# Startup rework: a full-depth weight buffer, the first two pairs' block-diagonal weights built on two engines, an earlier mix of pair 1, and renumbered selection semaphores

A Trainium2 kernel in raw Bass, reviewed for correctness before it was run.

## The reference

~~~python
import numpy as np
import jax
import jax.numpy as jnp
def _softmax(x, axis=-1):
    return jax.nn.softmax(x, axis=axis)
def _gelu(x):
    return jax.nn.gelu(x, approximate=True)
def _silu(x):
    return jax.nn.silu(x)
def _sigmoid(x):
    return jax.nn.sigmoid(x)
def _layernorm(x, axis=-1, eps=1e-05):
    m = jnp.mean(x, axis=axis, keepdims=True)
    v = jnp.var(x, axis=axis, keepdims=True)
    return (x - m) / jnp.sqrt(v + eps)
def _scatter_add(tgt, idx, src, axis=0):
    return tgt.at[idx].add(src)
def _segment_sum(src, seg, n):
    return jax.ops.segment_sum(src, seg, n)
kernel_name = 'mk_adaln_ffn_d1_seqx_r4_e3015e'
def setup_inputs(seed: int=0):
    np.random.seed(seed)
    _w = jnp.asarray
    def _rec_inputs():
        import jax
        import jax.numpy as jnp
        _rk = jax.random.key(seed)
        x = -7.109e-05 + 0.9999 * jax.random.normal(jax.random.fold_in(_rk, 1), (64, 64, 1024), jnp.float32)
        _lenS = 64 - jax.random.randint(jax.random.fold_in(_rk, 7), (64,), 0, max(1, 64 // 4) + 1, jnp.int32)
        _lenS2 = 64 - jax.random.randint(jax.random.fold_in(_rk, 8), (64,), 0, max(1, 64 // 4) + 1, jnp.int32)
        itok_B_0_15 = jax.random.randint(jax.random.fold_in(_rk, 11), (64,), 0, 16, jnp.int32)
        return (x, itok_B_0_15)
    x, itok_B_0_15 = _rec_inputs()
    def _L0_cond_setup():
        import jax, jax.numpy as jnp
        import numpy as np
        NUM_CONDITIONS = 16
        IN_CH = 64
        OUT_CH = 64
        B = 64
        T = 1024
        key = jax.random.key(seed)
        k_x, k_w, k_c = jax.random.split(key, 3)
        x = jax.random.normal(k_x, (B, IN_CH, T), dtype=jnp.float32)
        bound = float(np.sqrt(6.0 / IN_CH))
        weights = jax.random.uniform(k_w, (NUM_CONDITIONS, IN_CH, OUT_CH), dtype=jnp.float32, minval=-bound, maxval=bound)
        condition = jax.random.randint(k_c, (B,), 0, NUM_CONDITIONS, dtype=jnp.int64)
        return {'x': x, 'weights': weights, 'condition': condition}
    _L0_cond_all = _L0_cond_setup()
    _L0_cond_in = {k: v for k, v in _L0_cond_all.items() if k in ('weights',)}
    del _L0_cond_all
    def _L0_ffn_setup():
        import jax, jax.numpy as jnp
        import numpy as np
        B, S, D_IN, D_OUT = (2, 512, 1024, 1024)
        E, K, R = (8, 2, 16)
        SCALING = 32.0 / 16.0
        key = jax.random.key(seed)
        ks = jax.random.split(key, 6)
        x = jax.random.normal(ks[0], (B, S, D_IN), dtype=jnp.float32)
        gate_w = jax.random.normal(ks[1], (E, D_IN), dtype=jnp.float32) * 0.02
        base_w = jax.random.normal(ks[2], (D_OUT, D_IN), dtype=jnp.float32) * 0.02
        base_b = jax.random.normal(ks[3], (D_OUT,), dtype=jnp.float32) * 0.02
        lora_A = jax.random.normal(ks[4], (E, R, D_IN), dtype=jnp.float32) * 0.02
        lora_B = jax.random.normal(ks[5], (E, D_OUT, R), dtype=jnp.float32) * 0.02
        return {'x': x, 'gate_w': gate_w, 'base_w': base_w, 'base_b': base_b, 'lora_A': lora_A, 'lora_B': lora_B}
    _L0_ffn_all = _L0_ffn_setup()
    _L0_ffn_in = {k: v for k, v in _L0_ffn_all.items() if k in ('gate_w', 'base_w', 'base_b', 'lora_A', 'lora_B')}
    del _L0_ffn_all
    return {'x': x, 'itok_B_0_15': itok_B_0_15, 'L0_cond_weights': _L0_cond_in['weights'], 'L0_ffn_gate_w': _L0_ffn_in['gate_w'], 'L0_ffn_base_w': _L0_ffn_in['base_w'], 'L0_ffn_base_b': _L0_ffn_in['base_b'], 'L0_ffn_lora_A': _L0_ffn_in['lora_A'], 'L0_ffn_lora_B': _L0_ffn_in['lora_B']}
def reference(x, itok_B_0_15, L0_cond_weights, L0_ffn_gate_w, L0_ffn_base_w, L0_ffn_base_b, L0_ffn_lora_A, L0_ffn_lora_B):
    import jax
    import jax.numpy as jnp
    def _L0_cond_ref(x, weights, condition):
        import jax, jax.numpy as jnp
        import numpy as np
        NUM_CONDITIONS = 16
        IN_CH = 64
        OUT_CH = 64
        B = 64
        T = 1024
        W = weights[condition]
        return jnp.einsum('bct,bcd->bdt', x, W)
    def _L0_ffn_ref(x, gate_w, base_w, base_b, lora_A, lora_B):
        import jax, jax.numpy as jnp
        import numpy as np
        B, S, D_IN, D_OUT = (2, 512, 1024, 1024)
        E, K, R = (8, 2, 16)
        SCALING = 32.0 / 16.0
        gate_logits = jnp.einsum('bsd,ed->bse', x, gate_w)
        weights, selected = jax.lax.top_k(gate_logits, K)
        weights = jax.nn.softmax(weights.astype(jnp.float32), axis=2).astype(x.dtype)
        result = jnp.einsum('bsd,od->bso', x, base_w) + base_b
        w_full = jnp.sum(jax.nn.one_hot(selected, E, dtype=x.dtype) * weights[..., None], axis=2)
        low = jnp.einsum('bsd,erd->ebsr', x, lora_A)
        lora_out = jnp.einsum('ebsr,eor,bse->bso', low, lora_B, w_full)
        result = result + SCALING * lora_out
        return result
    x = x + _L0_ffn_ref(_L0_cond_ref(x, L0_cond_weights, itok_B_0_15), L0_ffn_gate_w, L0_ffn_base_w, L0_ffn_base_b, L0_ffn_lora_A, L0_ffn_lora_B)
    return x
_drawn_inputs = setup_inputs
def setup_inputs(seed=0):
    import zlib
    import numpy as np
    out = dict(_drawn_inputs(seed))
    spreads = {}
    factors = {'L0_ffn_base_b': 4.057}
    for name, (base, spread) in spreads.items():
        noise = np.random.default_rng([zlib.crc32(name.encode()), seed]).standard_normal(out[name].shape)
        drawn = base * np.exp(spread * noise) if base else spread * noise
        out[name] = jnp.asarray(drawn.astype(out[name].dtype))
    for name, factor in factors.items():
        out[name] = (out[name] * factor).astype(out[name].dtype)
    return out
~~~

## The kernel before

This version passed the check below.

~~~python
from contextlib import ExitStack
import concourse.bass as bass
from concourse import mybir
ALU = mybir.AluOpType
ACT = mybir.ActivationFunctionType
F32 = mybir.dt.float32
F32R = mybir.dt.float32r
I32 = mybir.dt.int32
U32 = mybir.dt.uint32
AX_X = mybir.AxisListType.X
P = 128
TOP_K = 2
SCALING = 32.0 / 16.0
def adaln_ffn_kernel(
    nc: bass.Bass,
    x: bass.AP,
    condition: bass.AP,
    cond_w: bass.AP,
    proj_w: bass.AP,
    lora_b: bass.AP,
    base_b: bass.AP,
    out: bass.AP,
):
    B, CH, T = x.shape
    O = out.shape[2]
    ER = lora_b.shape[0]
    N = proj_w.shape[1]
    NE = N - O - ER
    RANK = ER // NE
    KT = T // P
    CONDITIONS = cond_w.shape[1] // CH
    PAIRS = B * CH // P
    HALF_K = KT // 2
    SQ = 32
    QUARTERS = P // SQ
    TQ = T // QUARTERS
    assert 2 * CH == P and ER == P and T == 2 * 512 and PAIRS % 4 == 0 and O % 8 == 0
    BW = (N + 2) // 3 + (N + 2) // 3 % 2
    BANKS = [(0, BW), (BW, 2 * BW), (2 * BW, N)]
    TAIL = O - 2 * BW
    RANKS = (TAIL, TAIL + ER)
    GATES = (TAIL + ER, TAIL + ER + NE)
    STAGES = 4
    x_pairs = x.rearrange("(n two) c t -> n (two c) t", two=2)
    w_blocks = proj_w.rearrange("(p k) n -> k p n", k=KT)
    out_pairs = out.rearrange("(n two) c o -> n (two c) o", two=2)
    with ExitStack() as ctx:
        def sb(name, shape, dt):
            return ctx.enter_context(nc.sbuf_tensor(name, shape, dt))
        def sem(name):
            return ctx.enter_context(nc.semaphore(name))
        w_raw = sb("w_raw", [P, STAGES, N], F32)
        w_hi = sb("w_hi", [P, KT, N], F32R)
        w_lo = sb("w_lo", [P, KT, N], F32R)
        lb_raw = sb("lb_raw", [P, O], F32)
        lb_hi = sb("lb_hi", [P, O], F32R)
        lb_lo = sb("lb_lo", [P, O], F32R)
        bias = sb("bias", [P, O], F32)
        cw = sb("cw", [P, cond_w.shape[1]], F32)
        cw_parts = sb("cw_parts", [P, 2, cond_w.shape[1]], F32R)
        cond_sb = sb("cond_sb", [1, B], I32)
        ident = sb("ident", [P, P], F32)
        earlier = sb("earlier", [P, NE, NE], F32)
        x_sb = sb("x_sb", [P, 4, T], F32)
        x_parts = sb("x_parts", [P, 2, T], F32R)
        w_pair = sb("w_pair", [P, 2, P], F32)
        w_sel = sb("w_sel", [P, 2, 2, P], F32R)
        y_moved = sb("y_moved", [P, QUARTERS, TQ], F32)
        y_turned = sb("y_turned", [P, QUARTERS, KT, SQ], F32)
        y_hi = sb("y_hi", [P, 2, KT, P], F32R)
        y_lo = sb("y_lo", [P, 2, KT, P], F32R)
        res = sb("res", [P, 4, O], F32)
        logits_sb = sb("logits_sb", [P, NE], F32)
        top = sb("top", [P, 1], F32)
        below = sb("below", [P, NE], F32)
        exps = sb("exps", [P, NE], F32)
        greater = sb("greater", [P, NE, NE], F32)
        ties = sb("ties", [P, NE, NE], F32)
        rank = sb("rank", [P, NE], F32)
        chosen = sb("chosen", [P, NE], F32)
        sum_exps = sb("sum_exps", [P, 1], F32)
        scale = sb("scale", [P, 1], F32)
        gate = sb("gate", [P, NE], F32)
        low = sb("low", [P, ER], F32)
        lowT_hi = sb("lowT_hi", [P, P], F32R)
        lowT_lo = sb("lowT_lo", [P, P], F32R)
        acc = ctx.enter_context(nc.psum_tensor("acc", [P, 2, 3, 512], F32))
        mixed = ctx.enter_context(nc.psum_tensor("mixed", [P, 2, 512], F32))
        cond_in = sem("cond_in")
        cw_in = sem("cw_in")
        w_in = [sem(f"w_in{i}") for i in range(STAGES)]
        lb_in = sem("lb_in")
        bias_in = sem("bias_in")
        w_hi_ready = sem("w_hi_ready")
        w_ready = sem("w_ready")
        lb_hi_ready = sem("lb_hi_ready")
        lb_ready = sem("lb_ready")
        w_zero = sem("w_zero")
        cw_hi_ready = sem("cw_hi_ready")
        cw_ready = sem("cw_ready")
        ident_zero = sem("ident_zero")
        consts_ready = sem("consts_ready")
        x_in = [sem(f"x_in{i}") for i in range(4)]
        stored = [sem(f"stored{i}") for i in range(4)]
        x_hi_ready = sem("x_hi_ready")
        x_split = sem("x_split")
        moved = sem("moved")
        turned = sem("turned")
        sel_ready = sem("sel_ready")
        mix_done = sem("mix_done")
        y_hi_ready = sem("y_hi_ready")
        y_ready = sem("y_ready")
        proj_done = sem("proj_done")
        logits_ready = sem("logits_ready")
        top_ready = sem("top_ready")
        below_ready = sem("below_ready")
        exp_ready = sem("exp_ready")
        compared = sem("compared")
        ties_ready = sem("ties_ready")
        ahead_ready = sem("ahead_ready")
        rank_ready = sem("rank_ready")
        chosen_ready = sem("chosen_ready")
        sum_exps_ready = sem("sum_exps_ready")
        scale_ready = sem("scale_ready")
        gate_ready = sem("gate_ready")
        low_ready = sem("low_ready")
        lowT_done = sem("lowT_done")
        lowT_hi_ready = sem("lowT_hi_ready")
        lowT_ready = sem("lowT_ready")
        lora_done = sem("lora_done")
        sum_ready = sem("sum_ready")
        res_ready = sem("res_ready")
        def turned_half(h):
            return y_turned[:, :, h * HALF_K:(h + 1) * HALF_K, :].rearrange("p g k m -> p k g m")
        block = ctx.enter_context(nc.Block())
        LOOPS = (PAIRS - 4) // 4
        @block.sync
        def _(sp):
            sp.dma_start(cond_sb[:, :], condition).then_inc(cond_in, 16)
            for half in range(2):
                sp.dma_start(cw[half * CH:(half + 1) * CH, :], cond_w).then_inc(cw_in, 16)
            def load_x(j, c):
                sp.dma_start(x_sb[:, c % 4, :], x_pairs[4 * j + c]).then_inc(x_in[c % 4], 16)
            load_x(0, 0)
            for k in range(KT):
                if k >= STAGES:
                    sp.wait_ge(w_hi_ready, k - STAGES + 1)
                    sp.wait_ge(w_ready, k - STAGES + 1)
                sp.dma_start(w_raw[:, k % STAGES, :], w_blocks[k]).then_inc(w_in[k % STAGES], 16)
                if k == 3:
                    load_x(0, 1)
            load_x(0, 2)
            sp.dma_start(bias[:, :], base_b.partition_broadcast(P)).then_inc(bias_in, 16)
            sp.dma_start(lb_raw[:, :], lora_b).then_inc(lb_in, 16)
            load_x(0, 3)
            def store(j, c):
                sp.wait_ge(res_ready, 4 * j + c + 1)
                sp.dma_start(out_pairs[4 * j + c], res[:, c % 4, :]).then_inc(stored[c % 4], 16)
            with sp.Fori(0, (PAIRS - 4) // 4) as j:
                for u in range(4):
                    sp.wait_ge(sum_ready, 4 * j + u + 3)
                    load_x(j, u + 4)
                    store(j, u)
            for n in range(PAIRS - 4, PAIRS - 1):
                store(0, n)
            last = PAIRS - 1
            sp.wait_ge(res_ready, PAIRS)
            sp.dma_start(out_pairs[last, :, 0:BW], res[:, last % 4, 0:BW]).then_inc(stored[last % 4], 16)
            sp.dma_start(out_pairs[last, :, 2 * BW:O], res[:, last % 4, 2 * BW:O]).then_inc(stored[last % 4], 16)
            sp.wait_ge(res_ready, PAIRS + 1)
            sp.dma_start(out_pairs[last, :, BW:2 * BW], res[:, last % 4, BW:2 * BW]).then_inc(stored[last % 4], 16)
            for i in range(4):
                sp.wait_ge(stored[i], 16 * (PAIRS // 4 + (2 if i == last % 4 else 0)))
        @block.gpsimd
        def _(pool):
            nc.gpsimd.memset(w_pair[:, :, :], 0.0).then_inc(w_zero, 1)
            nc.gpsimd.memset(w_sel[:, :, :, :].bitcast(F32), 0.0).then_inc(w_zero, 1)
            nc.gpsimd.memset(ident[:, :], 0.0).then_inc(ident_zero, 1)
            nc.gpsimd.memset(earlier[:, :, :], 0.0).then_inc(ident_zero, 1)
            pool.wait_ge(ident_zero, 2)
            for e in range(1, NE):
                nc.gpsimd.memset(earlier[:, e, 0:e], 1.0).then_inc(consts_ready, 1)
            nc.gpsimd.affine_select(out=ident[:, :], in_=ident[:, :], compare_op=ALU.not_equal, fill=1.0, base=0,
                                    pattern=[[-1, P]], channel_multiplier=1).then_inc(consts_ready, 1)
            def select(j, c):
                n = 4 * j + c
                whole = c < 2
                if c == 0:
                    pool.wait_ge(consts_ready, NE)
                elif c < 3:
                    pool.wait_ge(sel_ready, 2 * c)
                else:
                    pool.wait_ge(sum_ready, n)
                if c == 2:
                    pool.wait_ge(cw_ready, 1)
                if c >= 2:
                    pool.wait_ge(mix_done, 2 * n - 2)
                for b in range(2):
                    if b == 1:
                        pool.wait_ge(sel_ready, 2 * n + b)
                    half = slice(b * CH, (b + 1) * CH)
                    cond = pool.value_load(cond_sb[0:1, bass.ds(8 * j + 2 * c + b, 1)], min_val=0,
                                           max_val=CONDITIONS - 1)
                    if whole:
                        done = nc.gpsimd.tensor_copy(w_pair[half, c, half], cw[half, bass.ds(cond * CH, CH)])
                    else:
                        done = nc.gpsimd.tensor_copy(w_sel[half, c % 2, :, half],
                                                     cw_parts[half, :, bass.ds(cond * CH, CH)])
                    done.then_inc(sel_ready, 1)
            def add_bias(j, c):
                n = 4 * j + c
                if c >= 4:
                    pool.wait_ge(stored[c % 4], 16 * (j + c // 4))
                pool.wait_ge(x_in[c % 4], 16 * (j + c // 4 + 1))
                pool.wait_ge(sel_ready, 2 * n + 2 if c >= 3 else 6)
                nc.gpsimd.tensor_tensor(res[:, c % 4, :], x_sb[:, c % 4, :], bias[:, :], ALU.add).then_inc(sum_ready, 1)
            pool.wait_ge(cond_in, 16)
            pool.wait_ge(cw_in, 32)
            pool.wait_ge(w_zero, 2)
            select(0, 0)
            select(0, 1)
            pool.wait_ge(cw_hi_ready, 1)
            pool.wait_ge(sel_ready, 4)
            nc.gpsimd.tensor_tensor(cw_parts[:, 1, :], cw[:, :], cw_parts[:, 0, :].bitcast(F32), ALU.subtract) \
                .then_inc(cw_ready, 1)
            select(0, 2)
            pool.wait_ge(bias_in, 16)
            for n in range(3):
                add_bias(0, n)
            select(0, 3)
            add_bias(0, 3)
            with pool.Fori(0, (PAIRS - 4) // 4) as j:
                for u in (4, 5, 6, 7):
                    select(j, u)
                    add_bias(j, u)
        @block.scalar
        def _(act):
            def y_high(j, c, h):
                n = 4 * j + c
                if c >= 2:
                    act.wait_ge(proj_done, n - 1)
                    act.wait_ge(turned, 2 * (n - 2) + h + 1)
                    y = turned_half(h)
                else:
                    act.wait_ge(mix_done, 2 * n + h + 1)
                    y = mixed[:, h, :].rearrange("p (k m) -> p k m", m=P)
                high = y_hi[:, c % 2, h * HALF_K:(h + 1) * HALF_K, :]
                if c >= 2:
                    high = high.rearrange("p k (g m) -> p k g m", m=SQ)
                nc.scalar.copy(high, y).then_inc(y_hi_ready, 1)
            def move(j, c):
                n = 4 * j + c
                if c >= 3:
                    act.wait_ge(turned, 2 * (n - 3) + 2)
                for h in range(2):
                    act.wait_ge(mix_done, 2 * n + h + 1)
                    for q in (2 * h, 2 * h + 1):
                        for g in range(QUARTERS):
                            last = nc.scalar.copy(y_moved[q * SQ:(q + 1) * SQ, g, :],
                                                  mixed[g * SQ:(g + 1) * SQ, h, q % 2 * TQ:(q % 2 + 1) * TQ])
                    last.then_inc(moved, 1)
            def x_high(j, c):
                n = 4 * j + c
                act.wait_ge(x_in[c % 4], 16 * (j + c // 4 + 1))
                if c >= 3:
                    act.wait_ge(mix_done, 2 * n)
                nc.scalar.copy(x_parts[:, 0, :], x_sb[:, c % 4, :]).then_inc(x_hi_ready, 1)
            def gate_exp(j, c):
                act.wait_ge(below_ready, 4 * j + c + 1)
                nc.scalar.activation(exps[:, :], below[:, :], ACT.Exp).then_inc(exp_ready, 1)
            def lowT_high(j, c):
                act.wait_ge(lowT_done, 4 * j + c + 1)
                if c >= 1:
                    act.wait_ge(lora_done, 4 * j + c)
                nc.scalar.copy(lowT_hi[:, :], mixed[:, 0, 0:P]).then_inc(lowT_hi_ready, 1)
            for k in range(KT):
                if k == 0:
                    y_high(0, 0, 0)
                if k == 1:
                    y_high(0, 0, 1)
                act.wait_ge(w_in[k % STAGES], 16 * (k // STAGES + 1))
                nc.scalar.copy(w_hi[:, k, :], w_raw[:, k % STAGES, :]).then_inc(w_hi_ready, 1)
                if k == 2:
                    act.wait_ge(cw_in, 32)
                    nc.scalar.copy(cw_parts[:, 0, :], cw[:, :]).then_inc(cw_hi_ready, 1)
            y_high(0, 1, 0)
            y_high(0, 1, 1)
            x_high(0, 2)
            act.wait_ge(lb_in, 16)
            nc.scalar.copy(lb_hi[:, :], lb_raw[:, :]).then_inc(lb_hi_ready, 1)
            def step(j, c, split=True, ahead=True):
                gate_exp(j, c - 1)
                if ahead:
                    move(j, c + 1)
                lowT_high(j, c - 1)
                if ahead:
                    y_high(j, c + 1, 0)
                    y_high(j, c + 1, 1)
                if split:
                    x_high(j, c + 2)
            step(0, 1)
            with act.Fori(0, LOOPS) as j:
                for u in (2, 3, 4, 5):
                    step(j, u)
            step(0, PAIRS - 2, split=False)
            step(0, PAIRS - 1, split=False, ahead=False)
            gate_exp(0, PAIRS - 1)
            lowT_high(0, PAIRS - 1)
        @block.vector
        def _(dve):
            def y_low(j, c, h):
                dve.wait_ge(y_hi_ready, 2 * (4 * j + c) + h + 1)
                ks = slice(h * HALF_K, (h + 1) * HALF_K)
                y = turned_half(h) if c >= 2 else mixed[:, h, :].rearrange("p (k m) -> p k m", m=P)
                high = y_hi[:, c % 2, ks, :].bitcast(F32)
                low_part = y_lo[:, c % 2, ks, :]
                if c >= 2:
                    high = high.rearrange("p k (g m) -> p k g m", m=SQ)
                    low_part = low_part.rearrange("p k (g m) -> p k g m", m=SQ)
                nc.vector.tensor_tensor(low_part, y, high, ALU.subtract).then_inc(y_ready, 1)
            def turn(j, c):
                dve.wait_ge(moved, 2 * (4 * j + c - 2) + 2)
                squares = y_moved[:, :, :].rearrange("p g (a k) -> p g k a", k=KT)
                for h in range(2):
                    ks = slice(h * HALF_K, (h + 1) * HALF_K)
                    nc.vector.transpose(y_turned[:, :, ks, :], squares[:, :, ks, :]).then_inc(turned, 1)
            def x_low(j, c):
                dve.wait_ge(x_hi_ready, 4 * j + c - 1)
                nc.vector.tensor_tensor(x_parts[:, 1, :], x_sb[:, c % 4, :], x_parts[:, 0, :].bitcast(F32),
                                        ALU.subtract).then_inc(x_split, 1)
            def gating(j, c):
                n = 4 * j + c + 1
                logits = logits_sb[:, :]
                here = logits.unsqueeze(2).broadcast_to([P, NE, NE])
                other = logits.unsqueeze(1).broadcast_to([P, NE, NE])
                dve.wait_ge(proj_done, n)
                nc.vector.tensor_copy(logits_sb[:, :], acc[:, c % 2, 2, GATES[0]:GATES[1]]).then_inc(logits_ready, 1)
                dve.wait_ge(logits_ready, n)
                nc.vector.reduce_max(top[:, :], logits, AX_X).then_inc(top_ready, 1)
                nc.vector.tensor_tensor(ties[:, :, :], other, here, ALU.is_equal).then_inc(compared, 1)
                dve.wait_ge(top_ready, n)
                nc.vector.tensor_scalar(below[:, :], logits, top[:, :], None, ALU.subtract).then_inc(below_ready, 1)
                nc.vector.tensor_tensor(greater[:, :, :], other, here, ALU.is_gt).then_inc(compared, 1)
                dve.wait_ge(compared, 2 * n)
                nc.vector.tensor_tensor(ties[:, :, :], ties[:, :, :], earlier[:, :, :], ALU.mult) \
                    .then_inc(ties_ready, 1)
                dve.wait_ge(ties_ready, n)
                nc.vector.tensor_tensor(greater[:, :, :], greater[:, :, :], ties[:, :, :], ALU.add) \
                    .then_inc(ahead_ready, 1)
                dve.wait_ge(ahead_ready, n)
                nc.vector.reduce_sum(rank[:, :], greater[:, :, :], AX_X).then_inc(rank_ready, 1)
                dve.wait_ge(rank_ready, n)
                dve.wait_ge(exp_ready, n)
                nc.vector.scalar_tensor_tensor(out=chosen[:, :], in0=rank[:, :], scalar=float(TOP_K), in1=exps[:, :],
                                               op0=ALU.is_lt, op1=ALU.mult).then_inc(chosen_ready, 1)
                dve.wait_ge(chosen_ready, n)
                nc.vector.reduce_sum(sum_exps[:, :], chosen[:, :], AX_X).then_inc(sum_exps_ready, 1)
                dve.wait_ge(sum_exps_ready, n)
                nc.vector.reciprocal(scale[:, :], sum_exps[:, :]).then_inc(scale_ready, 1)
                dve.wait_ge(scale_ready, n)
                nc.vector.tensor_scalar(gate[:, :], chosen[:, :], scale[:, :], SCALING, ALU.mult, ALU.mult) \
                    .then_inc(gate_ready, 1)
                dve.wait_ge(gate_ready, n)
                if c >= 1:
                    dve.wait_ge(lowT_done, n - 1)
                nc.vector.tensor_tensor(low[:, :].rearrange("p (e r) -> p e r", r=RANK),
                                        acc[:, c % 2, 2, RANKS[0]:RANKS[1]].rearrange("p (e r) -> p e r", r=RANK),
                                        gate[:, :].unsqueeze(2).broadcast_to([P, NE, RANK]), ALU.mult) \
                    .then_inc(low_ready, 1)
            def lowT_low(j, c):
                n = 4 * j + c + 1
                dve.wait_ge(lowT_hi_ready, n)
                nc.vector.tensor_tensor(lowT_lo[:, :], mixed[:, 0, 0:P], lowT_hi[:, :].bitcast(F32), ALU.subtract) \
                    .then_inc(lowT_ready, 1)
            def finish(j, c):
                n = 4 * j + c + 1
                dve.wait_ge(lora_done, n)
                dve.wait_ge(sum_ready, n)
                add_bank(c, slice(0, 2))
                add_bank(c, 2).then_inc(res_ready, 1)
            def add_bank(c, b):
                if type(b) is slice:
                    part = res[:, c % 4, 0:2 * BW].rearrange("p (b m) -> p b m", b=2)
                    return nc.vector.tensor_tensor(part, acc[:, c % 2, b, 0:BW], part, ALU.add)
                lo, hi = BANKS[b][0], min(BANKS[b][1], O)
                part = res[:, c % 4, lo:hi]
                return nc.vector.tensor_tensor(part, acc[:, c % 2, b, 0:hi - lo], part, ALU.add)
            for k in range(KT):
                if k == 0:
                    y_low(0, 0, 0)
                if k == 1:
                    y_low(0, 0, 1)
                dve.wait_ge(w_hi_ready, k + 1)
                nc.vector.tensor_tensor(w_lo[:, k, :], w_raw[:, k % STAGES, :], w_hi[:, k, :].bitcast(F32),
                                        ALU.subtract).then_inc(w_ready, 1)
            y_low(0, 1, 0)
            y_low(0, 1, 1)
            x_low(0, 2)
            dve.wait_ge(lb_hi_ready, 1)
            nc.vector.tensor_tensor(lb_lo[:, :], lb_raw[:, :], lb_hi[:, :].bitcast(F32), ALU.subtract) \
                .then_inc(lb_ready, 1)
            dve.wait_ge(consts_ready, NE)
            def step(j, c, split=True, ahead=True):
                gating(j, c - 1)
                if ahead:
                    turn(j, c + 1)
                lowT_low(j, c - 1)
                if ahead:
                    y_low(j, c + 1, 0)
                    y_low(j, c + 1, 1)
                finish(j, c - 1)
                if split:
                    x_low(j, c + 2)
            step(0, 1)
            with dve.Fori(0, LOOPS) as j:
                for u in (2, 3, 4, 5):
                    step(j, u)
            step(0, PAIRS - 2, split=False)
            step(0, PAIRS - 1, split=False, ahead=False)
            gating(0, PAIRS - 1)
            lowT_low(0, PAIRS - 1)
            dve.wait_ge(lora_done, PAIRS)
            dve.wait_ge(sum_ready, PAIRS)
            add_bank(PAIRS - 1, 2)
            add_bank(PAIRS - 1, 0).then_inc(res_ready, 1)
            dve.wait_ge(lora_done, PAIRS + 1)
            add_bank(PAIRS - 1, 1).then_inc(res_ready, 1)
        @block.tensor
        def _(pe):
            PRODUCTS = [(y_hi, w_hi), (y_hi, w_lo), (y_lo, w_hi)]
            def project(c, k, b, product):
                y_part, w_part = PRODUCTS[product]
                lo, hi = BANKS[b]
                return nc.tensor.matmul(acc[:, c % 2, b, 0:hi - lo], y_part[:, c % 2, k, :], w_part[:, k, lo:hi],
                                        start=(k == 0 and product == 0), stop=(k == KT - 1 and product == 2))
            def mix_early(c, h):
                if h == 0:
                    pe.wait_ge(x_in[c], 16)
                    pe.wait_ge(sel_ready, 2 * c + 2)
                x_blocks = x_sb[:, c, :].rearrange("p (m k) -> p k m", k=KT)
                for k in range(HALF_K):
                    last = nc.tensor.matmul(mixed[:, h, k * P:(k + 1) * P], x_blocks[:, h * HALF_K + k, :],
                                            w_pair[:, c, :], start=True, stop=True)
                last.then_inc(mix_done, 1)
            def mix(j, c):
                n = 4 * j + c
                pe.wait_ge(x_split, n - 1)
                pe.wait_ge(sel_ready, 2 * n + 2)
                if c >= 3:
                    pe.wait_ge(moved, 2 * (n - 2))
                    pe.wait_ge(lowT_ready, n - 2)
                for h in range(2):
                    for w_part, x_part in ((0, 0), (0, 1), (1, 0)):
                        last = nc.tensor.matmul(mixed[:, h, :], w_sel[:, c % 2, w_part, :],
                                                x_parts[:, x_part, h * 512:(h + 1) * 512],
                                                start=(w_part + x_part == 0), stop=(w_part == 1))
                    last.then_inc(mix_done, 1)
            def transpose_low(j, c):
                pe.wait_ge(low_ready, 4 * j + c + 1)
                nc.tensor.transpose(mixed[:, 0, 0:P], low[:, :], ident[:, :]).then_inc(lowT_done, 1)
            def experts(c, b):
                lo, hi = BANKS[b][0], min(BANKS[b][1], O)
                for low_part, lb_part in ((lowT_hi, lb_hi), (lowT_hi, lb_lo), (lowT_lo, lb_hi)):
                    last = nc.tensor.matmul(acc[:, c % 2, b, 0:hi - lo], low_part[:, :], lb_part[:, lo:hi],
                                            start=False, stop=(low_part is lowT_lo), skip_group_check=True)
                return last
            def first_step():
                for k in range(KT):
                    if k % HALF_K == 0:
                        pe.wait_ge(y_hi_ready, k // HALF_K + 1)
                    pe.wait_ge(w_hi_ready, k + 1)
                    for b in range(3):
                        project(0, k, b, 0)
                    pe.wait_ge(w_ready, k + 1)
                    for b in range(3):
                        project(0, k, b, 1)
                    if k % HALF_K == 0:
                        pe.wait_ge(y_ready, k // HALF_K + 1)
                    for b in range(3):
                        done = project(0, k, b, 2)
                    if k == 5:
                        mix_early(1, 0)
                    if k == 6:
                        mix_early(1, 1)
                done.then_inc(proj_done, 1)
            def step(j, c):
                s = 4 * j + c
                if c >= 2:
                    mix(j, c + 1)
                if c >= 2:
                    pe.wait_ge(res_ready, s - 1)
                for k in range(KT):
                    if k % HALF_K == 0:
                        pe.wait_ge(y_ready, 2 * s + k // HALF_K + 1)
                    for product in range(3):
                        for b in range(3):
                            done = project(c, k, b, product)
                    if k == 1 and c == 1:
                        mix(j, c + 1)
                    if k == 3:
                        pe.wait_ge(moved, 2 * (s - 1) + 1)
                        transpose_low(j, c - 1)
                    if k == 5:
                        if c == 1:
                            pe.wait_ge(lb_ready, 1)
                        pe.wait_ge(lowT_ready, s)
                        for b in range(3):
                            last = experts(c - 1, b)
                        last.then_inc(lora_done, 1)
                done.then_inc(proj_done, 1)
            def last_step(c):
                pe.wait_ge(res_ready, c - 1)
                pe.wait_ge(y_ready, 2 * c + 2)
                for b in (2, 0, 1):
                    for k in range(KT):
                        for product in range(3):
                            done = project(c, k, b, product)
                        if b == 2 and k == 5:
                            transpose_low(0, c - 1)
                        if b == 1 and k == 0:
                            transpose_low(0, c)
                        if b == 1 and k == 4:
                            pe.wait_ge(lowT_ready, c + 1)
                            experts(c, 2)
                            experts(c, 0).then_inc(lora_done, 1)
                    if b == 2:
                        done.then_inc(proj_done, 1)
                        pe.wait_ge(lowT_ready, c)
                        for before in range(3):
                            last = experts(c - 1, before)
                        last.then_inc(lora_done, 1)
                    if b == 1:
                        experts(c, 1).then_inc(lora_done, 1)
            pe.wait_ge(consts_ready, NE)
            mix_early(0, 0)
            mix_early(0, 1)
            first_step()
            step(0, 1)
            with pe.Fori(0, LOOPS) as j:
                for u in (2, 3, 4, 5):
                    step(j, u)
            step(0, PAIRS - 2)
            last_step(PAIRS - 1)
def kernel(**inputs):
    import numpy as np
    import concourse.bacc as bacc
    from concourse.bass_utils import run_bass_kernel_spmd
    x = np.ascontiguousarray(inputs["x"])
    lora_a = np.asarray(inputs["L0_ffn_lora_A"])
    E, R, T = lora_a.shape
    base_w = np.asarray(inputs["L0_ffn_base_w"])
    cond_w = np.asarray(inputs["L0_cond_weights"])
    arrays = {
        "x": x,
        "condition": np.ascontiguousarray(inputs["itok_B_0_15"]).reshape(1, -1),
        "cond_w": np.ascontiguousarray(cond_w.transpose(1, 0, 2)).reshape(cond_w.shape[1], -1),
        "proj_w": np.ascontiguousarray(np.concatenate(
            [base_w, lora_a.reshape(E * R, T), np.asarray(inputs["L0_ffn_gate_w"])]).T),
        "lora_b": np.ascontiguousarray(np.asarray(inputs["L0_ffn_lora_B"]).transpose(0, 2, 1)).reshape(E * R, -1),
        "base_b": np.ascontiguousarray(inputs["L0_ffn_base_b"]),
    }
    nc = bacc.Bacc("TRN2", target_bir_lowering=False, num_devices=1)
    args = [nc.dram_tensor(f"in_{name}", a.shape, mybir.dt.from_np(a.dtype), kind="ExternalInput").ap()
            for name, a in arrays.items()]
    shape = (x.shape[0], x.shape[1], base_w.shape[0])
    out = nc.dram_tensor("out", shape, mybir.dt.float32, kind="ExternalOutput").ap()
    adaln_ffn_kernel(nc, *args, out)
    r = run_bass_kernel_spmd(nc, [{f"in_{name}": a for name, a in arrays.items()}], core_ids=[0])
    return r.results[0]["out"]
~~~

## The change

The change shortens the prologue. All eight projection-weight blocks get their own buffer and semaphore, so the loads no longer wait for the hi/lo split. The condition table arrives in one 128-partition DMA on the Activation queue. GpSimd fills the lower half and VectorE the upper half of `w_pair` for pairs 0 and 1. The mix of pair 1 moves from k=5/6 to k=0 of the first projection, and the `lb_lo` split is put off until after the first gating.

~~~diff
--- before.py
+++ after.py
@@ -28,8 +28,9 @@
     NE = N - O - ER
     RANK = ER // NE
     KT = T // P
     CONDITIONS = cond_w.shape[1] // CH
+    assert cond_w.shape[0] == P
     PAIRS = B * CH // P
     HALF_K = KT // 2
     SQ = 32
     QUARTERS = P // SQ
@@ -39,18 +40,17 @@
     BANKS = [(0, BW), (BW, 2 * BW), (2 * BW, N)]
     TAIL = O - 2 * BW
     RANKS = (TAIL, TAIL + ER)
     GATES = (TAIL + ER, TAIL + ER + NE)
-    STAGES = 4
     x_pairs = x.rearrange("(n two) c t -> n (two c) t", two=2)
     w_blocks = proj_w.rearrange("(p k) n -> k p n", k=KT)
     out_pairs = out.rearrange("(n two) c o -> n (two c) o", two=2)
     with ExitStack() as ctx:
         def sb(name, shape, dt):
             return ctx.enter_context(nc.sbuf_tensor(name, shape, dt))
         def sem(name):
             return ctx.enter_context(nc.semaphore(name))
-        w_raw = sb("w_raw", [P, STAGES, N], F32)
+        w_raw = sb("w_raw", [P, KT, N], F32)
         w_hi = sb("w_hi", [P, KT, N], F32R)
         w_lo = sb("w_lo", [P, KT, N], F32R)
         lb_raw = sb("lb_raw", [P, O], F32)
         lb_hi = sb("lb_hi", [P, O], F32R)
@@ -87,16 +87,18 @@
         acc = ctx.enter_context(nc.psum_tensor("acc", [P, 2, 3, 512], F32))
         mixed = ctx.enter_context(nc.psum_tensor("mixed", [P, 2, 512], F32))
         cond_in = sem("cond_in")
         cw_in = sem("cw_in")
-        w_in = [sem(f"w_in{i}") for i in range(STAGES)]
+        w_in = [sem(f"w_in{k}") for k in range(KT)]
         lb_in = sem("lb_in")
         bias_in = sem("bias_in")
         w_hi_ready = sem("w_hi_ready")
         w_ready = sem("w_ready")
         lb_hi_ready = sem("lb_hi_ready")
         lb_ready = sem("lb_ready")
         w_zero = sem("w_zero")
+        first_lower = sem("first_lower")
+        first_upper = sem("first_upper")
         cw_hi_ready = sem("cw_hi_ready")
         cw_ready = sem("cw_ready")
         ident_zero = sem("ident_zero")
         consts_ready = sem("consts_ready")
@@ -136,19 +138,14 @@
         LOOPS = (PAIRS - 4) // 4
         @block.sync
         def _(sp):
             sp.dma_start(cond_sb[:, :], condition).then_inc(cond_in, 16)
-            for half in range(2):
-                sp.dma_start(cw[half * CH:(half + 1) * CH, :], cond_w).then_inc(cw_in, 16)
             def load_x(j, c):
                 sp.dma_start(x_sb[:, c % 4, :], x_pairs[4 * j + c]).then_inc(x_in[c % 4], 16)
             load_x(0, 0)
             for k in range(KT):
-                if k >= STAGES:
-                    sp.wait_ge(w_hi_ready, k - STAGES + 1)
-                    sp.wait_ge(w_ready, k - STAGES + 1)
-                sp.dma_start(w_raw[:, k % STAGES, :], w_blocks[k]).then_inc(w_in[k % STAGES], 16)
-                if k == 3:
+                sp.dma_start(w_raw[:, k, :], w_blocks[k]).then_inc(w_in[k], 16)
+                if k == 0:
                     load_x(0, 1)
             load_x(0, 2)
             sp.dma_start(bias[:, :], base_b.partition_broadcast(P)).then_inc(bias_in, 16)
             sp.dma_start(lb_raw[:, :], lora_b).then_inc(lb_in, 16)
@@ -181,47 +178,41 @@
             for e in range(1, NE):
                 nc.gpsimd.memset(earlier[:, e, 0:e], 1.0).then_inc(consts_ready, 1)
             nc.gpsimd.affine_select(out=ident[:, :], in_=ident[:, :], compare_op=ALU.not_equal, fill=1.0, base=0,
                                     pattern=[[-1, P]], channel_multiplier=1).then_inc(consts_ready, 1)
+            def select_first(c):
+                cond = pool.value_load(cond_sb[0:1, 2 * c:2 * c + 1], min_val=0, max_val=CONDITIONS - 1)
+                nc.gpsimd.tensor_copy(w_pair[0:CH, c, 0:CH], cw[0:CH, bass.ds(cond * CH, CH)]) \
+                    .then_inc(first_lower, 1)
             def select(j, c):
                 n = 4 * j + c
-                whole = c < 2
-                if c == 0:
-                    pool.wait_ge(consts_ready, NE)
-                elif c < 3:
-                    pool.wait_ge(sel_ready, 2 * c)
+                if c == 2:
+                    pool.wait_ge(cw_ready, 1)
                 else:
                     pool.wait_ge(sum_ready, n)
-                if c == 2:
-                    pool.wait_ge(cw_ready, 1)
-                if c >= 2:
-                    pool.wait_ge(mix_done, 2 * n - 2)
+                pool.wait_ge(mix_done, 2 * n - 2)
                 for b in range(2):
                     if b == 1:
-                        pool.wait_ge(sel_ready, 2 * n + b)
+                        pool.wait_ge(sel_ready, 2 * n - 3)
                     half = slice(b * CH, (b + 1) * CH)
                     cond = pool.value_load(cond_sb[0:1, bass.ds(8 * j + 2 * c + b, 1)], min_val=0,
                                            max_val=CONDITIONS - 1)
-                    if whole:
-                        done = nc.gpsimd.tensor_copy(w_pair[half, c, half], cw[half, bass.ds(cond * CH, CH)])
-                    else:
-                        done = nc.gpsimd.tensor_copy(w_sel[half, c % 2, :, half],
-                                                     cw_parts[half, :, bass.ds(cond * CH, CH)])
-                    done.then_inc(sel_ready, 1)
+                    nc.gpsimd.tensor_copy(w_sel[half, c % 2, :, half], cw_parts[half, :, bass.ds(cond * CH, CH)]) \
+                        .then_inc(sel_ready, 1)
             def add_bias(j, c):
                 n = 4 * j + c
                 if c >= 4:
                     pool.wait_ge(stored[c % 4], 16 * (j + c // 4))
                 pool.wait_ge(x_in[c % 4], 16 * (j + c // 4 + 1))
-                pool.wait_ge(sel_ready, 2 * n + 2 if c >= 3 else 6)
+                pool.wait_ge(sel_ready, 2 * n - 2 if c >= 3 else 2)
                 nc.gpsimd.tensor_tensor(res[:, c % 4, :], x_sb[:, c % 4, :], bias[:, :], ALU.add).then_inc(sum_ready, 1)
             pool.wait_ge(cond_in, 16)
-            pool.wait_ge(cw_in, 32)
+            pool.wait_ge(cw_in, 16)
             pool.wait_ge(w_zero, 2)
-            select(0, 0)
-            select(0, 1)
+            select_first(0)
+            select_first(1)
             pool.wait_ge(cw_hi_ready, 1)
-            pool.wait_ge(sel_ready, 4)
+            pool.wait_ge(first_lower, 2)
             nc.gpsimd.tensor_tensor(cw_parts[:, 1, :], cw[:, :], cw_parts[:, 0, :].bitcast(F32), ALU.subtract) \
                 .then_inc(cw_ready, 1)
             select(0, 2)
             pool.wait_ge(bias_in, 16)
@@ -234,8 +225,9 @@
                     select(j, u)
                     add_bias(j, u)
         @block.scalar
         def _(act):
+            act.dma_start(cw[:, :], cond_w).then_inc(cw_in, 16)
             def y_high(j, c, h):
                 n = 4 * j + c
                 if c >= 2:
                     act.wait_ge(proj_done, n - 1)
@@ -272,20 +264,24 @@
                 act.wait_ge(lowT_done, 4 * j + c + 1)
                 if c >= 1:
                     act.wait_ge(lora_done, 4 * j + c)
                 nc.scalar.copy(lowT_hi[:, :], mixed[:, 0, 0:P]).then_inc(lowT_hi_ready, 1)
-            for k in range(KT):
-                if k == 0:
-                    y_high(0, 0, 0)
-                if k == 1:
-                    y_high(0, 0, 1)
-                act.wait_ge(w_in[k % STAGES], 16 * (k // STAGES + 1))
-                nc.scalar.copy(w_hi[:, k, :], w_raw[:, k % STAGES, :]).then_inc(w_hi_ready, 1)
-                if k == 2:
-                    act.wait_ge(cw_in, 32)
-                    nc.scalar.copy(cw_parts[:, 0, :], cw[:, :]).then_inc(cw_hi_ready, 1)
+            def w_high(k):
+                act.wait_ge(w_in[k], 16)
+                nc.scalar.copy(w_hi[:, k, :], w_raw[:, k, :]).then_inc(w_hi_ready, 1)
+            w_high(0)
+            y_high(0, 0, 0)
+            y_high(0, 0, 1)
+            w_high(1)
+            w_high(2)
+            act.wait_ge(cw_in, 16)
+            nc.scalar.copy(cw_parts[:, 0, :], cw[:, :]).then_inc(cw_hi_ready, 1)
+            w_high(3)
             y_high(0, 1, 0)
+            w_high(4)
             y_high(0, 1, 1)
+            for k in range(5, KT):
+                w_high(k)
             x_high(0, 2)
             act.wait_ge(lb_in, 16)
             nc.scalar.copy(lb_hi[:, :], lb_raw[:, :]).then_inc(lb_hi_ready, 1)
             def step(j, c, split=True, ahead=True):
@@ -384,25 +380,36 @@
                     return nc.vector.tensor_tensor(part, acc[:, c % 2, b, 0:BW], part, ALU.add)
                 lo, hi = BANKS[b][0], min(BANKS[b][1], O)
                 part = res[:, c % 4, lo:hi]
                 return nc.vector.tensor_tensor(part, acc[:, c % 2, b, 0:hi - lo], part, ALU.add)
-            for k in range(KT):
-                if k == 0:
-                    y_low(0, 0, 0)
-                if k == 1:
-                    y_low(0, 0, 1)
+            def w_low(k):
                 dve.wait_ge(w_hi_ready, k + 1)
-                nc.vector.tensor_tensor(w_lo[:, k, :], w_raw[:, k % STAGES, :], w_hi[:, k, :].bitcast(F32),
+                nc.vector.tensor_tensor(w_lo[:, k, :], w_raw[:, k, :], w_hi[:, k, :].bitcast(F32),
                                         ALU.subtract).then_inc(w_ready, 1)
+            dve.wait_ge(cond_in, 16)
+            dve.wait_ge(cw_in, 16)
+            dve.wait_ge(w_zero, 2)
+            for c in range(2):
+                cond = dve.value_load(cond_sb[0:1, 2 * c + 1:2 * c + 2], min_val=0, max_val=CONDITIONS - 1)
+                nc.vector.tensor_copy(w_pair[CH:P, c, CH:P], cw[CH:P, bass.ds(cond * CH, CH)]).then_inc(first_upper, 1)
+            w_low(0)
+            y_low(0, 0, 0)
+            y_low(0, 0, 1)
+            for k in range(1, 4):
+                w_low(k)
             y_low(0, 1, 0)
+            w_low(4)
             y_low(0, 1, 1)
+            for k in range(5, KT):
+                w_low(k)
             x_low(0, 2)
-            dve.wait_ge(lb_hi_ready, 1)
-            nc.vector.tensor_tensor(lb_lo[:, :], lb_raw[:, :], lb_hi[:, :].bitcast(F32), ALU.subtract) \
-                .then_inc(lb_ready, 1)
             dve.wait_ge(consts_ready, NE)
             def step(j, c, split=True, ahead=True):
                 gating(j, c - 1)
+                if c == 1:
+                    dve.wait_ge(lb_hi_ready, 1)
+                    nc.vector.tensor_tensor(lb_lo[:, :], lb_raw[:, :], lb_hi[:, :].bitcast(F32), ALU.subtract) \
+                        .then_inc(lb_ready, 1)
                 if ahead:
                     turn(j, c + 1)
                 lowT_low(j, c - 1)
                 if ahead:
@@ -435,18 +442,19 @@
                                         start=(k == 0 and product == 0), stop=(k == KT - 1 and product == 2))
             def mix_early(c, h):
                 if h == 0:
                     pe.wait_ge(x_in[c], 16)
-                    pe.wait_ge(sel_ready, 2 * c + 2)
+                    pe.wait_ge(first_lower, c + 1)
+                    pe.wait_ge(first_upper, c + 1)
                 x_blocks = x_sb[:, c, :].rearrange("p (m k) -> p k m", k=KT)
                 for k in range(HALF_K):
                     last = nc.tensor.matmul(mixed[:, h, k * P:(k + 1) * P], x_blocks[:, h * HALF_K + k, :],
                                             w_pair[:, c, :], start=True, stop=True)
                 last.then_inc(mix_done, 1)
             def mix(j, c):
                 n = 4 * j + c
                 pe.wait_ge(x_split, n - 1)
-                pe.wait_ge(sel_ready, 2 * n + 2)
+                pe.wait_ge(sel_ready, 2 * n - 2)
                 if c >= 3:
                     pe.wait_ge(moved, 2 * (n - 2))
                     pe.wait_ge(lowT_ready, n - 2)
                 for h in range(2):
@@ -477,11 +485,11 @@
                     if k % HALF_K == 0:
                         pe.wait_ge(y_ready, k // HALF_K + 1)
                     for b in range(3):
                         done = project(0, k, b, 2)
-                    if k == 5:
+                    if k == 0:
                         mix_early(1, 0)
-                    if k == 6:
+                        pe.wait_ge(y_ready, 2)
                         mix_early(1, 1)
                 done.then_inc(proj_done, 1)
             def step(j, c):
                 s = 4 * j + c
@@ -549,12 +557,13 @@
     lora_a = np.asarray(inputs["L0_ffn_lora_A"])
     E, R, T = lora_a.shape
     base_w = np.asarray(inputs["L0_ffn_base_w"])
     cond_w = np.asarray(inputs["L0_cond_weights"])
+    cond_cols = cond_w.transpose(1, 0, 2).reshape(cond_w.shape[1], -1)
     arrays = {
         "x": x,
         "condition": np.ascontiguousarray(inputs["itok_B_0_15"]).reshape(1, -1),
-        "cond_w": np.ascontiguousarray(cond_w.transpose(1, 0, 2)).reshape(cond_w.shape[1], -1),
+        "cond_w": np.ascontiguousarray(np.concatenate([cond_cols, cond_cols])),
         "proj_w": np.ascontiguousarray(np.concatenate(
             [base_w, lora_a.reshape(E * R, T), np.asarray(inputs["L0_ffn_gate_w"])]).T),
         "lora_b": np.ascontiguousarray(np.asarray(inputs["L0_ffn_lora_B"]).transpose(0, 2, 1)).reshape(E * R, -1),
         "base_b": np.ascontiguousarray(inputs["L0_ffn_base_b"]),
~~~

## The check

The check is the build for the chip, then a run in the instruction-level simulator with its race detector on. The run must end, and the outputs must be finite and agree with the reference within bounds. The ways it can end:

A. it passes
B. a data race: two accesses to the same memory (SBUF, PSUM or DRAM) that nothing orders, a PSUM bank conflict among them
C. a semaphore race: a wait that different increments can meet, or an increment or clear that is not ordered with a wait and can change what the wait sees
D. deadlock or hang: instructions wait on each other for ever, whether the build finds the cycle, the simulator stops, or the run times out
E. NaN or inf turns up in an output or on the way
F. wrong values: finite, but they differ from the reference by more than the check allows
G. a read of memory that was never written or still holds another tile's data, or an access out of bounds
H. the build refuses the kernel: no space, an operand or instruction that the hardware rules do not allow, or a check of the builder such as low-precision accumulation
I. the chip stops the program with an error

## The review, before the run

**SBUF space.** `w_raw` grows from 18,560 to 37,120 bytes per partition.
- The three weight arrays take 111,360, the lora arrays 12,288, and bias, `cw` and `cw_parts` 16,384.
- `x_sb` and `res` take 32,768, and `x_parts`, `y_hi` and `y_lo` 24,576.
- `y_moved` and `y_turned` take 8,192, `w_pair` and `w_sel` 3,072, and `cond_sb`, `ident` and `earlier` 1,024.
- The gating and low tensors take about 2,336 with 32-byte padding.

The total is about 212,000. The Trainium skill's SBUF page leaves 224 − 16, about 208 KiB. It fits with under 1 KiB spare, which makes this the place that deserves the least trust. Semaphores number about 59 of the 256 on the core, of which some are reserved.

**`w_pair`.** GpSimd zeroes it. Both writers wait `w_zero` ≥ 2, `cond_in` and `cw_in` ≥ 16. They write disjoint blocks, `[0:CH, c, 0:CH]` and `[CH:P, c, CH:P]`. PE waits `first_lower` and `first_upper` ≥ c+1. Each semaphore has one incrementing engine, so no wait mixes engines. The two increments on each have no wait between them. The old code already relied on that order: `turned` on VectorE, and `sum_ready` from three consecutive `add_bias` calls on GpSimd. Both GpSimd copies cover the same partitions, so the same cores run them in order.

**`value_load`.** The copies in `select_first` and on VectorE are no longer separated by completion waits. No memory is shared between them, and `cond_sb` is guarded by `cond_in`. The index is at most 15·64+64 = 1024, in bounds.

**`sel_ready`.** It now starts at pair 2. After select n it holds 2(n−2)+2 = 2n−2, which matches `mix` and `add_bias`. The b=1 wait of 2n−3 matches the b=0 copy. For c<3, `add_bias` waits 2, which is select(0,2). In loop trips c runs 4..7 with n = 4j+c, so the same formula holds.

**`w_sel` and `x_sb` reuse.** `mix_done` ≥ 2n−2 still means mix n−2 is complete. `load_x(0,4)` waits `sum_ready` ≥ 3, behind select(0,2) and its `mix_done` ≥ 2, so `mix_early(0)` has finished with slot 0. Slot 1 goes through select(0,3) and `mix_done` ≥ 4.

**PSUM `mixed`.** At k=0 PE has waited `y_ready` ≥ 1 before `mix_early(1, 0)` overwrites bank 0. It then runs `pe.wait_ge(y_ready, 2)` before bank 1. `y_low` waits on `y_high`, so both readers are done. `mix(0,2)` overwrites bank 1 behind `y_ready` ≥ 3 plus `x_split` ≥ 1. `x_low(0,2)` still follows `y_low(0,1,1)` in VectorE order, so this is safe.

**Counts and order.** ACT issues `w_high` 0..7 and the four `y_high` in ascending order. VectorE does the same for `w_low` and `y_low`. Each `w_in[k]` receives 16 and is waited at 16. `cw_in` receives 16 from one DMA.

**Deadlock.** `mix_early(0)` needs only loads, constants and the two copies. ACT then supplies `w_high(0)` and both pair-0 halves, and VectorE supplies `w_ready` 1 and `y_ready` 1 and 2. PE then gives `mix_done` 3 and 4 before anyone needs `w_hi_ready` 5. GpSimd's wait on `cw_hi_ready` comes after both first selections. `lb_lo` needs ACT's `lb_hi`, issued before ACT's `step`, while PE needs `lb_ready` only at k=5 of step 1, after `gating(0,0)` can run. No cycle was found.

**Constants.** Dropping GpSimd's own `consts_ready` wait is safe, because PE and VectorE each wait for all eight increments before using `ident` or `earlier`.

**Host layout and numerics.** `cond_cols` is stacked twice to [128, 1024], satisfying the assert and reproducing the two old half loads. The arithmetic is unchanged, and every new buffer is written before it is read.

Chances: A 87, B 3, C 3, D 1, E 0.5, F 1, G 0.5, H 3.5, I 0.5.
Forecast: A

## The result

The version passed the check. It also gave the right result on a Trainium2 chip.

## Why

The check passed and the chip gave the right result. No run with a part left out is shown, so each slip below is worked out from the code and marked not run.

**PSUM `mixed`, pair 0 to pair 1.** This is the sharpest reuse. The mix of pair 1 moved from k=5 and k=6 to k=0. Bank 0 is read by ACT's `y_high(0, 0, 0)` and VectorE's `y_low(0, 0, 0)`. PE has passed `pe.wait_ge(y_ready, k // HALF_K + 1)` with value 1 before product 2, so `mix_early(1, 0)` comes after both readers.

Bank 1 is ordered by the added line `pe.wait_ge(y_ready, 2)`. In the old place the wait at k=4 already gave that value. Had the calls moved without the new line, `mix_early(1, 1)` could overwrite bank 1 while pair 0's second half was still being split. That would be a data race (not run).

**The first two blocks' writers.** `w_pair` is now filled by two engines, and each has its own semaphore. PE waits for both: `pe.wait_ge(first_lower, c + 1)` and `pe.wait_ge(first_upper, c + 1)`. With one shared `sel_ready` and the old wait of 2 for c=0, GpSimd's two copies alone could have met the wait while VectorE's upper block was still zero (not run).

Both writers wait `w_zero` ≥ 2, so neither copy can be wiped by the memset.

**Renumbered `sel_ready`.** Pairs 0 and 1 no longer increment it, so every count falls by four. After select n it stands at 2(n−2)+2 = 2n−2, which is what `mix` waits for. The last mix, n=31, waits for 60, and pairs 2 to 31 give 60 increments.

The constant in `add_bias` went from 6 to 2 as well. Left at 6, GpSimd would stop for ever. `add_bias(0, 0)` stands before `select(0, 3)` in the same stream, and only 2 increments precede it (not run).

**Weight blocks.** `w_raw` is no longer reused: `w_raw[:, k, :]` and `w_in[k]` are separate for every k. That is why the two waits before each late load could go. Keeping four slots without those waits would have let block 4 overwrite block 0 before its split (not run).

**Interleaving on ACT and VectorE.** `y_high(0, 1, 0)` follows `w_high(3)` on ACT and needs `mix_done` 3. PE gives it in `first_step` at k=0. By then PE has waited for `consts_ready` 8, `x_in[0]` and `x_in[1]`, the two `first_` counts at 2, `y_hi_ready` 1, `w_hi_ready` 1, `w_ready` 1 and `y_ready` 1. All of these come from loads, from ACT's code ahead of its wait, or from VectorE and GpSimd code that needs nothing later from ACT, so no cycle closes. VectorE's `y_low(0, 1, 0)` follows the same order.

**`mix(0, 2)` over pair 1's data.** PE has seen `y_ready` 3, then `x_split` 1. `x_low(0, 2)` stands after `y_low(0, 1, 1)` on VectorE, so bank 1's last reader is done. This order is unchanged.

**`x_sb` slots.** `load_x(0, 4)` waits `sum_ready` 3. That lies behind `select(0, 2)` with `mix_done` ≥ 2, so `mix_early` has finished with slot 0. `load_x(0, 5)` waits 4, behind `select(0, 3)` with `mix_done` ≥ 4.

**Space.** The tensors add up to about 212,000 bytes per partition. The SBUF page of the Trainium skill leaves about 208 KiB. The passing build shows that they fit.

The evidence does not settle how much room is left, whether the start became faster, or whether GpSimd and VectorE hold each other up over their shared port.

## On a chip

A simulator pass leaves open whether the eight GpSimd cores, which the Trainium skill's GPSIMD page says are not ordered by program order alone, stay in step on silicon. The code's two `select_first` copies have no wait between them, but they read `cw`, which no GpSimd instruction writes, and touch the same partitions in separate columns. The chip run came out right, though nothing shown says how often it was repeated.

## The review in hindsight

The forecast was right. The step that decided it was the PSUM paragraph: it placed `mix_early(1, 0)` after `y_ready` ≥ 1 and then found `pe.wait_ge(y_ready, 2)` ahead of the write to bank 1. That is the one wait the move to k=0 made necessary.

The second deciding step was the count `2n−2` for `sel_ready`, checked against the waits in `mix`, `select` and `add_bias`, including the constant for c<3.

It named SBUF space as the least trusted place and left 3.5 for H. Its sum of about 212,000 against about 208 KiB rested on an assumed 32-byte padding, which it stated, and the build bore out that everything fits. No real flaw was found in the steps that carried the forecast.

## What to carry to other kernels

When a producer moves earlier in a stream, list the waits that the old place had already passed and add back those the buffer's readers still need. When some increments leave a semaphore, recompute every wait on it, constants included, at the first and last trip. When one job is divided between two engines, give each its own semaphore, so that one engine's increments cannot stand in for the other's. When a buffer is deepened to remove waits, sum the SBUF bytes against the usable limit.
